# A change to a kernel

A Trainium2 kernel in raw Bass. Each change is traced through the code before it is run; then its result is given, and at the end why.

## The inputs

The reference program's inputs, by name, type and shape:

~~~text
L0_attn_u: float32 [4, 1024, 256]
L0_attn_Wq: float32 [256, 256]
L0_attn_bq: float32 [256]
L0_attn_Wk: float32 [256, 256]
L0_attn_bk: float32 [256]
L0_attn_Wv: float32 [256, 256]
L0_attn_bv: float32 [256]
L0_attn_ssm_k_kernel: float32 [256, 512]
L0_attn_ssm_k_D: float32 [256]
L0_attn_ssm_kernel: float32 [32, 512]
L0_attn_D: float32 [32]
L0_attn_Wo: float32 [256, 256]
L0_attn_bo: float32 [256]
L0_ffn_Wr: float32 [256, 8]
L0_ffn_W1: float32 [8, 256, 1024]
L0_ffn_W2: float32 [8, 1024, 256]
L0_c: float32 [4, 256]
L0_wmod: float32 [256, 1536]
~~~

## The kernel

This version passes the check below. Parts that the changes do not touch are left out, as marked.

~~~python
from contextlib import ExitStack, contextmanager
import numpy as np
import concourse.bass as bass
from concourse import mybir
ALU = mybir.AluOpType
ACT = mybir.ActivationFunctionType
AX = mybir.AxisListType
F32 = mybir.dt.float32
I32 = mybir.dt.int32
U32 = mybir.dt.uint32
F32R = mybir.dt.float32r
P = 128
B, L, D = 4, 1024, 256
TB = L // P
TILES = B * TB
DC = D // P
# ... lines 17 to 31 left out
E, F, TOPK = 8, 1024, 2
TOKENS = B * L
CAP = -(-TOKENS * TOPK * 5 // (4 * E))
SLOTS = E * CAP
FC = F // P
BLOCKS = CAP // P
# ... lines 38 to 45 left out
OUT_ROWS = TOKENS + CAP
# ... lines 47 to 50 left out
FIRST, PAIR, LAST = range(GROUPS), range(GROUPS, 3 * GROUPS), range(GROUPS, 2 * GROUPS)
PIECE = 512
PIECES = 2 * DC * F // PIECE
PIECES_OF = tuple(tuple(range(PIECES * g // GROUPS, PIECES * (g + 1) // GROUPS)) for g in range(GROUPS))
PIECES_OF_FIRST = ((),) + tuple(tuple(range(PIECES * g // (GROUPS - 1), PIECES * (g + 1) // (GROUPS - 1)))
                                for g in range(GROUPS - 1))
PASSES = ((0, 0), (0, 1), (1, 0))
ROUNDS = 5
BITS = 30
# ... lines 60 to 65 left out
def constants():
    block, parity, sample = np.meshgrid(np.arange(CT // 2), np.arange(2), np.arange(P), indexing="ij")
    t = (block * 2 * P + sample * 2 + parity).reshape(HALF, 1)
    m = np.arange(HALF // 2)[None, :]
    angle = 2 * np.pi * ((2 * m + 1) * t % (4 * HALF)) / (4 * HALF)
    forward = np.concatenate([np.cos(angle), -np.sin(angle)], axis=1).astype(np.float32)
    p = np.arange(P)
    same = (p[:, None] // 16) == (p[None, :] // 16)
    token = (np.arange(B)[None, None, :] * L + np.arange(TB)[None, :, None] * P + p[:, None, None]).reshape(P, TILES)
    code = np.where(token < HALF_ROWS, token - HALF_ROWS, token - HALF_ROWS + 1)
    trash = TOKENS + (np.arange(LISTS)[None, :] % BLOCKS) * P + p[:, None] - HALF_ROWS
    table = np.concatenate([np.tile(np.arange(1, P + 1), (P, 1)), np.tile(np.arange(LISTS), (P, 1)), code, trash], axis=1)
    return {
        "dft": forward,
        "idft": np.ascontiguousarray(forward.T),
        "ident": np.eye(P, dtype=np.float32),
# ... lines 82 to 88 stand in the diff
    }
class Chain:
    def __init__(self, eng, sem):
        self.eng, self.sem, self.base, self.n = eng, sem, 0, 0
    def link(self, instruction):
        self.n += 1
        instruction.then_inc(self.sem, 1)
        self.eng.wait_ge(self.sem, self.base + self.n)
    @contextmanager
    def loop(self, times, per):
        start = self.base + self.n
        with self.eng.Fori(0, times) as i:
            self.base, self.n = i * per + start, 0
            yield i
            assert self.n == per, (self.n, per)
        self.base, self.n = start + times * per, 0
def adaln_block(nc, u, w_qkv, b_all, k_taps, kD, ssm, sD, w_out, Wr, W1, W2, cT, wmod, K, out):
    with ExitStack() as ctx:
        def sb(name, shape, dt=F32):
            return ctx.enter_context(nc.sbuf_tensor(name, shape, dt))
        def sem(name):
            return ctx.enter_context(nc.semaphore(name))
        qkv = sb("qkv", [P, TILES, WIDE])
        qkv_at = nc.sbuf_base - 4 * TILES * WIDE
        arena = sb("arena", [P, ARENA])
# ... lines 114 to 116 left out
        ps = ctx.enter_context(nc.psum_tensor("ps", [P, 8, BANK], F32))
        def parts(name, start, shape):
            size = int(np.prod(shape[1:]))
# ... lines 120 to 130 left out
        wmod_a = region(T0 + 1024, DC * 2 * D).rearrange("p (c n) -> p c n", c=DC)
        wmod_b = region(IT, DC * 4 * D).rearrange("p (c n) -> p c n", c=DC)
# ... lines 133 to 159 left out
        mod_d = region(R2, 4096).rearrange("p (b m d) -> p b m d", b=B, m=4)
        x_again = [region(FT + 2048 * i, 2048).rearrange("p (t d) -> p t d", t=TB) for i in range(2)]
        yT = region(IT, 2048).rearrange("p (c t) -> p c t", c=DC)
        h2T = [region(start, 2048).rearrange("p (c t) -> p c t", c=DC) for start in (R1, R1 + 2048, IT + 2048, IT)]
# ... lines 164 to 170 left out
        gate_l = region(T0, 256)
# ... lines 172 to 177 left out
        junk = [region(T0 + start, 256) for start in (1792, 3072, 3328)]
# ... lines 179 to 196 left out
        w1_parts = [parts(f"w1_{i}", start, [P, DC * F]) for i, start in enumerate((R1, IT))]
# ... lines 198 to 200 left out
        xeT_parts = [[arena_r[:, R2 + 1024 * (2 * a + dc) + 256:R2 + 1024 * (2 * a + dc) + 768] for dc in range(DC)]
# ... lines 202 to 205 left out
        ident = sb("ident_sb", [P, P])
        group_ones = sb("group_ones_sb", [P, P])
        group_before = sb("group_before_sb", [P, P])
        sign = sb("sign_sb", [P, 2])
        eps = sb("eps", [P, 1])
        unread = sb("unread", [P, 1])
        c_sb = sb("c_sb", [P, DC, B])
        c_exp = sb("c_exp", [P, DC, B])
        siluT = sb("siluT", [P, DC, B])
        modT = sb("modT", [P, 4, DC, B])
        stats = sb("stats", [P, TB, 6])
        mean_var = sb("mean_var", [P, TB, 2])
        std = sb("std", [P, TB])
# ... lines 219 to 232 stand in the diff
        before = sb("before", [P, 1])
        mod_dram = nc.dram_tensor("mod_scratch", [B, 4 * D], F32)
        ssm_dram = nc.dram_tensor("ssm_scratch", [HEADS, PAD], F32)
        row_dram = nc.dram_tensor("row_scratch", [TOKENS, ROW], F32)
        chain_v, chain_g = sem("vector_chain"), sem("gpsimd_chain")
        idle_set, x_half_in, var_half, std_half, shift_half, h_half, wmod_late_in = (
            sem(n) for n in ("idle_set", "x_half_in", "var_half", "std_half", "shift_half", "h_half", "wmod_late_in"))
        consts_in, c_in, w_qkv_in, kk_in, kD_in, ssm_in, wmod_in, bias_in, dft_in, idft_in = (
            sem(n) for n in ("consts_in", "c_in", "w_qkv_in", "kk_in", "kD_in", "ssm_in", "wmod_in",
                             "bias_in", "dft_in", "idft_in"))
        eps_set, exp_c, siluT_ready, modT_psum, modT_ready, mod_psum, mod_read, mod_ready, mod_out = (
            sem(n) for n in ("eps_set", "exp_c", "siluT_ready", "modT_psum", "modT_ready", "mod_psum", "mod_read",
                             "mod_ready", "mod_out"))
        ident_in, wo_in = sem("ident_in"), sem("wo_in")
        kkT_ready, kk_spec_psum, ssm_ready, ssm_out = (
            sem(n) for n in ("kkT_ready",
                             "kk_spec_psum", "ssm_ready", "ssm_out"))
        kk_copied, taps_ready = sem("kk_copied"), sem("taps_ready")
        x_in = [sem(f"x_in{i}") for i in range(2)]
        w_qkv_high, w_qkv_low, h_full_ready, hT_low = (
            sem(n) for n in ("w_qkv_high", "w_qkv_low", "h_full_ready", "hT_low"))
        var_ready, std_ready, x_shift_ready, h_ready, hT_psum, hT_high, qkv_psum, qkv_ready = (
            sem(n) for n in ("var_ready", "std_ready", "x_shift_ready", "h_ready", "hT_psum", "hT_high", "qkv_psum",
                             "qkv_ready"))
        spec_psum, spec_ready, parity_used, conv_psum, conv_ready = (
            sem(n) for n in ("spec_psum", "spec_ready", "parity_used", "conv_psum", "conv_ready"))
        k_turned = [sem(f"k_turned{i}") for i in range(2)]
        fold_ready = [sem(f"fold_ready{parity}") for parity in range(2)]
        toep_in = [sem(f"toep_in{i}") for i in range(2)]
        toep_high, toep_low, kv_ready, kv_high, kv_low, mix_psum, mix_read, mod_d_in = (
            sem(n) for n in ("toep_high", "toep_low", "kv_ready", "kv_high", "kv_low", "mix_psum", "mix_read", "mod_d_in"))
        x_again_in = [sem(f"x_again_in{i}") for i in range(2)]
        wo_ready, head_summed, yT_psum, yT_ready, attn_psum, x2_ready, var2_ready, std2_ready = (
# ... lines 266 to 273 stand in the diff
            sem(n) for n in ("centred", "exp_done", "gate_ready", "gateT_psum", "count_ready",
                             "count_psum", "slots_ready", "slotT_psum"))
        w_high, w_low, xeT_high, xeT_low, hid_high, hid_low = (
            sem(n) for n in ("w_high", "w_low", "xeT_high", "xeT_low", "hid_high", "hid_low"))
        waited, table_in, gates_out, rows_out, x2_out = (
            sem(n) for n in ("waited", "table_in", "gates_out", "rows_out", "x2_out"))
        mark_psum, mark_copied = sem("mark_psum"), sem("mark_copied")
        lanes_ready, codes_ready, code_psum, rest_copied, from_ready, to_ready = (
            sem(n) for n in ("lanes_ready", "codes_ready", "code_psum", "rest_copied", "from_ready", "to_ready"))
        w_in = [sem(f"w_in{i}") for i in range(2)]
        xe_in = [sem(f"xe_in{g}") for g in range(GROUPS)]
        xeT_psum, hid_psum, ye_psum, ye_part, ye_sum, ye_ready = (
            sem(n) for n in ("xeT_psum", "hid_psum", "ye_psum", "ye_part", "ye_sum", "ye_ready"))
        added = [sem(f"added{i}") for i in range(RING)]
        modT_ps = ps[:, 0, 0:4 * DC * B].rearrange("p (m c b) -> p m c b", m=4, c=DC)
        tile_view = qkv[:, :, :].rearrange("p (t b) n -> p t b n", b=B)
        def rows_of(b, lo, hi):
            return tile_view[:, :, bass.ds(b, 1), lo:hi].rearrange("p t o n -> p t (o n)")
        def mod_of(table, b, m, shape):
            return table[:, bass.ds(b, 1), m, :].to_broadcast(shape)
        ALL = [P, TB, D]
# ... lines 295 to 297 left out
        def backwards(v):
            last = v[:, v.shape[1] - 1:v.shape[1]]
            return bass.AP(last.tensor, last.offset, [last.ap[0], [-1, v.shape[1]]])
# ... lines 301 to 311 left out
        def join_parities(dst, src):
            even, odd = (parity_tiles(src, o) for o in range(2))
            nc.vector.tensor_tensor(dst[:, 0:JR // 2], even, odd, ALU.add)
            return nc.vector.tensor_tensor(dst[:, JR // 2:JR], even, odd, ALU.subtract)
# ... lines 316 to 321 left out
        def turned_half(link):
            nc.vector.scalar_tensor_tensor(s_re[:, :, 1], s_im[:, :, 0], sign[:, 1:2], s_re[:, :, 1], ALU.mult, ALU.add)
# ... lines 324 to 347 left out
        def w_piece(q, part, piece):
            if piece >= PIECES // 2:
                f = 2 * (piece - PIECES // 2)
                return w2_parts[q][:, part, f:f + 2]
            return w1_parts[q][part][:, PIECE * piece:PIECE * piece + PIECE].rearrange("p (s f) -> p s f", f=D)
        def raw_piece(q, piece):
            return w_raw[q][:, 2 * piece:2 * piece + 2]
# ... lines 355 to 359 left out
        def _(sp):
# ... lines 361 to 365 left out
            sp.dma_start(ident[:], K["ident"]).then_inc(ident_in, 16)
            sp.dma_start(wqkvT, w_qkv.rearrange("(c p) n -> p c n", p=P)).then_inc(w_qkv_in, 16)
            sp.dma_start(x_buf[1], u_tiles[1]).then_inc(x_in[1], 16)
            sp.dma_start(bias, b_all.to_broadcast([P, 4 * D])).then_inc(bias_in, 16)
# ... lines 370 to 388 left out
            def load_toeplitz(h):
                shifted = bass.AP(ssm_dram, h * PAD, [[1, P], [1, TOEP]])
# ... lines 391 to 395 left out
            for unit in range(UNITS):
                e = slice(2 * D + columns(unit).start, 2 * D + columns(unit).stop)
                for parity in range(2):
                    sp.wait_ge(conv_ready, CT * unit + CT + (parity + 1) * CT // 2)
                    for half in range(2):
                        sp.dma_start(tile_view[parity::2, half::2, unit // 2, e],
# ... lines 402 to 406 left out
            for h in range(HEADS):
# ... lines 408 to 410 left out
                if h == 1:
                    sp.dma_start(woT, w_out.rearrange("(c p) n -> p c n", p=P)).then_inc(wo_in, 16)
                    for b in range(B):
                        sp.dma_start(mod_d[:, b].rearrange("p m d -> p (m d)"),
                                     mod_dram[b:b + 1, :].to_broadcast([P, 4 * D])).then_inc(mod_d_in, 16)
                if h == 3:
                    sp.wait_ge(mod_d_in, 16 * B)
                if 4 <= h < 4 + B:
                    sp.dma_start(row_tiles[h - 4, :, :, 0:D],
                                 mod_d[:, h - 4, 3:4, :].to_broadcast(ALL)).then_inc(gates_out, 16)
# ... lines 421 to 423 left out
            def load_weights(e, q):
                for c in range(DC):
# ... lines 426 to 429 left out
            for b in range(B):
                sp.wait_ge(x2_ready, b + 1)
                if b + 2 < B:
                    sp.dma_start(x_again[b % 2], u_tiles[b + 2]).then_inc(x_again_in[b % 2], 16)
                if b == 2:
                    sp.wait_ge(yT_psum, 4 * B)
                    load_weights(0, 0)
                sp.dma_start(out_tiles[b], tile_view[:, :, b, D:2 * D]).then_inc(x2_out, 16)
            for b in range(B):
                if b == 0:
# ... lines 440 to 446 stand in the diff
            for e in range(2, E):
                sp.wait_ge(w_low, PIECES * (e - 1))
                load_weights(e, e % 2)
        @block.gpsimd
        def _(pool):
            chain = Chain(pool, chain_g)
            chain.link(nc.gpsimd.memset(ssm_pad[0:HEADS, :], 0.0))
            pool.dma_start(ssm_pad[0:HEADS, P:P + TAPS], ssm).then_inc(ssm_in, 16)
            pool.dma_start(sD_sb[:], sD.rearrange("(h o) -> h o", o=1)).then_inc(ssm_in, 16)
            pool.dma_start(kD_row[0:1, :], kD.rearrange("(o d) -> o d", o=1)).then_inc(kD_in, 16)
            pool.wait_ge(ssm_in, 32)
            nc.gpsimd.tensor_tensor(ssm_pad[0:HEADS, TOEP - 1:TOEP], ssm_pad[0:HEADS, TOEP - 1:TOEP], sD_sb[:],
                                    ALU.add).then_inc(ssm_ready, 2)
            pool.wait_ge(w_qkv_high, 1)
            nc.gpsimd.tensor_tensor(wqkv_parts[0][1][:], wqkvT[:, 0], wqkv_parts[0][0][:].bitcast(F32),
                                    ALU.subtract).then_inc(w_qkv_low, 1)
            for b in range(B):
                for g in range(4):
                    high, low = (hT_parts[b % 2][a][:, g % 2, g // 2 * BANK:(g // 2 + 1) * BANK] for a in range(2))
                    pool.wait_ge(hT_high, 4 * b + g + 1)
                    nc.gpsimd.tensor_tensor(low, h_full[g % 2], high.bitcast(F32), ALU.subtract).then_inc(hT_low, 1)
                    if b == 0 and g == 1:
                        pool.wait_ge(kk_in, 16)
                        pool.wait_ge(kD_in, 16)
                        nc.gpsimd.tensor_tensor(kkT[0:1, 0, :], kkT[0:1, 0, :], kD_row[0:1, :], ALU.add).then_inc(kkT_ready, 1)
            with pool.Fori(0, HEADS // 2) as hh:
                for s in range(2):
                    h = hh * 2 + s
                    pool.wait_ge(toep_high, h + 1)
                    nc.gpsimd.tensor_tensor(toep_parts[s][1][:], backwards(toep_raw[s]), toep_parts[s][0][:].bitcast(F32),
                                            ALU.subtract).then_inc(toep_low, 1)
                    for g in range(4):
                        pool.wait_ge(kv_high, 4 * h + g + 1)
                        quarter = slice(512 * g, 512 * g + 512)
                        nc.gpsimd.tensor_tensor(kv_parts[s][1][:, quarter], kv_flat[s][:, quarter],
                                                kv_parts[s][0][:, quarter].bitcast(F32), ALU.subtract).then_inc(kv_low, 1)
            def weights_low(e, pieces):
                q = e % 2
                for piece in pieces:
                    pool.wait_ge(w_high, PIECES * e + piece + 1)
                    nc.gpsimd.tensor_tensor(w_piece(q, 1, piece), raw_piece(q, piece), w_piece(q, 0, piece).bitcast(F32),
                                            ALU.subtract).then_inc(w_low, 1)
            def gather(e, g):
                for j in range(FIRST_BLOCK[g], FIRST_BLOCK[g] + NB[g]):
                    column = e * BLOCKS + j
                    nc.gpsimd.indirect_dma_start(
                        qkv[:, 16 + j, D:WIDE], None, row_dram[:, :],
                        bass.IndirectOffsetOnAxis(ap=from_row[:, column:column + 1], axis=0)).then_inc(xe_in[g], 16)
            def add_rows(e, g):
                for j in range(FIRST_BLOCK[g], FIRST_BLOCK[g] + NB[g]):
                    column = e * BLOCKS + j
                    pool.wait_ge(ye_ready, column + 1)
                    if j == 0 and e >= 1:
                        for i in range(RING):
                            pool.wait_ge(added[i], 16 * len(range(i, column, RING)))
# ... lines 502 to 507 stand in the diff
            for g in range(GROUPS):
                gather(0, g)
            pool.wait_ge(x2_out, 16 * B)
            pool.wait_ge(to_ready, 1)
            for e in range(E):
                for g in range(GROUPS):
                    if e + 1 < E:
                        weights_low(e + 1, (PIECES_OF if e else PIECES_OF_FIRST)[g])
                    add_rows(e, g)
# ... lines 517 to 524 left out
        def _(act):
            def copy(dst, src):
                return nc.scalar.activation(dst, src, ACT.Copy)
# ... lines 528 to 530 left out
            nc.scalar.activation(unread[:], eps[:], ACT.Sqrt)
# ... lines 532 to 537 left out
            def normalize_x(b):
                act.wait_ge(var_ready, b + 1)
                first = TB // 2 if b == 0 else 0
                nc.scalar.activation(std[:, first:TB], mean_var[:, first:TB, 1], ACT.Sqrt, bias=eps[:]).then_inc(std_ready, 1)
                act.wait_ge(x_shift_ready, b + 1)
                scaled_rows(b, range(first, TB)).then_inc(h_ready, 1)
            def h_high(b, pieces=range(4)):
                for g in pieces:
                    half, dc = g // 2, g % 2
                    act.wait_ge(h_full_ready, 4 * b + g + 1)
                    copy(hT_parts[b % 2][0][:, dc, half * BANK:(half + 1) * BANK], h_full[g % 2]).then_inc(hT_high, 1)
            act.wait_ge(var_half, 1)
            nc.scalar.activation(std[:, 0:TB // 2], mean_var[:, 0:TB // 2, 1], ACT.Sqrt, bias=eps[:]).then_inc(std_half, 1)
# ... lines 551 to 553 left out
            for dc in range(DC):
                copy(wqkv_parts[dc][0][:], wqkvT[:, dc]).then_inc(w_qkv_high, 1)
# ... lines 556 to 568 left out
            def spec_out(unit):
                if unit >= 2:
                    act.wait_ge(parity_used, unit - 1)
                for j in range(JP):
                    act.wait_ge(spec_psum, JP * unit + j + 1)
                    copy(spectrum_of(unit)[:, 2 * j:2 * j + 2],
                         ps[:, j].rearrange("p (o h e) -> p o h e", o=2, h=2)).then_inc(spec_ready, 1)
            def conv_out(unit):
                for i, c in enumerate(BY_PARITY):
# ... lines 578 to 580 left out
                    copy(k_stage[:, c::CT, columns(unit)],
# ... lines 582 to 591 left out
            with act.Fori(0, HEADS // 2) as hh:
                for s in range(2):
# ... lines 594 to 596 left out
                    copy(toep_parts[s][0][:], backwards(toep_raw[s])).then_inc(toep_high, 1)
                    for g in range(4):
                        act.wait_ge(kv_ready, 4 * h + g + 1)
                        quarter = slice(512 * g, 512 * g + 512)
                        copy(kv_parts[s][0][:, quarter], kv_flat[s][:, quarter]).then_inc(kv_high, 1)
            def y_turned(b):
                for g in range(4):
                    act.wait_ge(yT_psum, 4 * b + g + 1)
                    copy(yT[:, g // 2, (g % 2) * BANK:(g % 2 + 1) * BANK], ps[:, g % 2]).then_inc(yT_ready, 1)
            def normalize(b):
                act.wait_ge(var2_ready, b + 1)
                nc.scalar.activation(std[:], mean_var[:, :, 1], ACT.Sqrt, bias=eps[:]).then_inc(std2_ready, 1)
                act.wait_ge(shift_ready, b + 1)
                for half in range(2):
                    for t in range(half * TB // 2, (half + 1) * TB // 2):
                        last = nc.scalar.activation(tile_view[:, t, b, 2 * D:3 * D], tile_view[:, t, b, D:2 * D], ACT.Identity,
                                                    scale=std[:, t:t + 1], bias=shift[:, t:t + 1])
                    last.then_inc(norm2_ready, 1)
            def h2_turned(b):
                for g in range(4):
                    half, dc = g // 2, g % 2
                    act.wait_ge(h2T_psum, 4 * b + g + 1)
                    nc.scalar.activation(h2T[b][:, dc, half * BANK:(half + 1) * BANK], ps[:, 2 + g % 2], ACT.Identity,
                                         scale=modT[:, 3, dc, b:b + 1], bias=modT[:, 1, dc, b:b + 1]).then_inc(h2T_ready, 1)
            def exponentials(b):
# ... lines 622 to 632 stand in the diff
            y_turned(1)
            normalize(0)
            for b in range(B):
                h2_turned(b)
                if b + 2 < B:
                    y_turned(b + 2)
                if b + 1 < B:
                    normalize(b + 1)
                if b + 2 < B:
                    exponentials(b)
            def weights_high(e, q, pieces):
                for piece in pieces:
# ... lines 645 to 655 stand in the diff
            def turned(n):
                for dc in range(DC):
                    act.wait_ge(xeT_psum, n + 1)
                    copy(xeT_parts[0][dc], ps[:, 6 + dc]).then_inc(xeT_high, 1)
            def groups(pair, ks):
                for k in ks:
                    e, g, n, kb, local = at(pair, k)
                    width = NB[g] * P
                    for f in range(FC):
                        act.wait_ge(hid_psum, FC * n + f + 1)
# ... lines 666 to 669 left out
                    if ks is not LAST:
                        kk = k // GROUPS + 1
                        pieces = (PIECES_OF_FIRST if ks is FIRST else PIECES_OF)[g]
                        if pieces and pieces[0] == 0:
                            act.wait_ge(w_in[kk % 2], 48 * (pair + kk // 2 + 1))
                        weights_high(e + 1, kk % 2, pieces)
                    for t in range(NB[g]):
# ... lines 677 to 680 left out
                        nc.scalar.activation(y_sb[i], ps[:, 4 + (local + t) % 2, D:2 * D], ACT.Copy,
                                             scale=prob_rows[:, FIRST_BLOCK[g] + t, bass.ds(e, 1)]).then_inc(ye_part, 1)
# ... lines 683 to 688 left out
        def _(dve):
            chain = Chain(dve, chain_v)
            link = chain.link
            def tt(o, a, b_, op):
                return nc.vector.tensor_tensor(o, a, b_, op)
# ... lines 694 to 700 left out
            def finish_stats(b):
# ... lines 702 to 710 left out
                nc.vector.scalar_tensor_tensor(shift[:, first:TB], mean_var[:, first:TB, 0], -1.0, std[:, first:TB],
                                               ALU.mult, ALU.mult).then_inc(x_shift_ready, 1)
                dve.wait_ge(x_shift_ready, b + 1)
            def first_half_stats():
# ... lines 715 to 724 left out
                nc.vector.scalar_tensor_tensor(shift[:, 0:TB // 2], mean_var[:, 0:TB // 2, 0], -1.0, std[:, 0:TB // 2],
                                               ALU.mult, ALU.mult).then_inc(shift_half, 1)
                dve.wait_ge(shift_half, 1)
            def h_rows(b, pieces=range(4)):
                for g in pieces:
                    dc = g % 2
# ... lines 731 to 733 left out
                    nc.vector.tensor_scalar(h_full[g % 2], ps[:, g], modT[:, 2, dc, b:b + 1], modT[:, 0, dc, b:b + 1],
                                            ALU.mult, ALU.add).then_inc(h_full_ready, 1)
# ... lines 736 to 760 left out
            def qkv_rows(b, t):
                dve.wait_ge(qkv_psum, TB * b + t + 1)
                bank = 4 + 2 * (t % 2)
                tt(qkv[:, t * B + b, 0:3 * D], ps[:, bank:bank + 2].rearrange("p a n -> p (a n)")[:, 0:3 * D], bias[:, 0:3 * D],
                   ALU.add).then_inc(qkv_ready, 1)
# ... lines 766 to 801 left out
            nc.vector.memset(eps[:], EPS).then_inc(eps_set, 1)
# ... lines 803 to 805 left out
            tt(siluT[:], c_sb[:], c_exp[:], ALU.mult).then_inc(siluT_ready, 1)
# ... lines 807 to 817 left out
            tt(wqkv_parts[1][1][:], wqkvT[:, 1], wqkv_parts[1][0][:].bitcast(F32), ALU.subtract).then_inc(w_qkv_low, 1)
# ... lines 819 to 867 left out
            def products(h, s):
                for g in range(4):
# ... lines 870 to 872 left out
                    tt(kv_buf[s][:, tiles], k_i, v_j, ALU.mult).then_inc(kv_ready, 1)
            def gate_and_sum(h, s):
                for g in range(4):
# ... lines 876 to 878 left out
                    tt(qy[g], ps[:, 4 * s + g].rearrange("p (t j i) -> p t j i", t=8, i=NJ), q_i,
                       ALU.mult).then_inc(mix_read, 1)
                    dve.wait_ge(mix_read, 4 * h + g + 1 + 8)
                    dve.sem_inc(waited, 1)
                    nc.vector.tensor_reduce(qkv[:, tiles, bass.ds(h * NJ, NJ)],
                                            qy[g], AX.X, ALU.add).then_inc(head_summed, 1)
# ... lines 885 to 897 left out
            dve.wait_ge(mod_d_in, 16 * B)
            dve.wait_ge(wo_in, 16)
            tt(bo_gated, bias[:, 3 * D:4 * D].unsqueeze(1).to_broadcast([P, B, D]), mod_d[:, :, 0, :], ALU.mult).then_inc(bo_ready, 1)
            gate_and_sum(HEADS - 2, 0)
            for b in range(B):
                tt(wo_gated[:, b], woT, mod_d[:, b, 0:1, :].to_broadcast([P, DC, D]), ALU.mult).then_inc(wo_ready, 1)
            gate_and_sum(HEADS - 1, 1)
            def add_bias(b):
                dve.wait_ge(bo_ready, 1)
                dve.wait_ge(x_again_in[b % 2], 16 * (b // 2 + 1))
                tt(x_again[b % 2], x_again[b % 2], bo_gated[:, b:b + 1, :].to_broadcast(ALL), ALU.add).then_inc(x_ready, 1)
            def residual(b):
# ... lines 910 to 912 left out
                tt(rows_of(b, D, 2 * D), att, x_again[b % 2], ALU.add).then_inc(x2_ready, 1)
                dve.wait_ge(x2_ready, b + 1)
                if b >= 1:
                    dve.wait_ge(norm2_ready, 2 * b)
# ... lines 917 to 925 left out
                nc.vector.scalar_tensor_tensor(shift[:], mean_var[:, :, 0], -1.0, std[:], ALU.mult, ALU.mult).then_inc(shift_ready, 1)
                dve.wait_ge(shift_ready, b + 1)
# ... lines 928 to 930 left out
            def centre_logits(b):
                row, greatest = of_row(logits, b), of_row(row_max, b)
                dve.wait_ge(logit_psum, b + 1)
                nc.vector.tensor_copy(row, ps[:, LOGIT_BANK[b], 0:TB * E].rearrange("p (t e) -> p t e", t=TB)).then_inc(logit_ready, 1)
                dve.wait_ge(logit_ready, b + 1)
                link(nc.vector.tensor_reduce(greatest, row, AX.X, ALU.max))
                tt(row, row, greatest.unsqueeze(2).to_broadcast(ROUTES), ALU.subtract).then_inc(centred, 1)
            def choose_experts(b):
                prob, total, lower = of_row(probs, b), of_row(row_sum, b), of_row(row_max, b)
                dve.wait_ge(exp_done, b + 1)
                link(nc.vector.tensor_reduce(total, prob, AX.X, ALU.add))
                link(nc.vector.reciprocal(total, total))
                link(tt(prob, prob, total.unsqueeze(2).to_broadcast(ROUTES), ALU.mult))
# ... lines 944 to 951 left out
                ids = expert_id[:].unsqueeze(1).to_broadcast(ROUTES)
                for which, op in ((lower, ALU.min), (total, ALU.max)):
                    last = tt(which, index[:, :, 0], index[:, :, 1], op)
                link(last)
                for which, mask in ((lower, first), (total, second)):
                    last = tt(of_row(mask, b), ids, which.unsqueeze(2).to_broadcast(ROUTES), ALU.is_equal)
                link(last)
                gate, mark = of_row(picked, b), of_row(routed, b)
                link(tt(mark, of_row(first, b), of_row(second, b), ALU.add))
                link(tt(gate, prob, mark, ALU.mult))
                link(nc.vector.tensor_scalar_add(mark, mark, -1.0))
                for r in range(2):
                    last = tt(gate_cols[:, r, :, b].rearrange("p e q -> p q e"), gate[:, r::2], mark[:, r::2], ALU.add)
# ... lines 965 to 967 left out
            residual(0)
            residual(1)
            for b in range(B):
                if b == B - 1:
                    choose_experts(b - 1)
                if b + 2 < B:
                    add_bias(b + 2)
                centre_logits(b)
                if b + 2 < B:
# ... lines 977 to 1010 stand in the diff
            link(nc.vector.tensor_copy(before[:], ps[:, 1, 0:1]))
            link(nc.vector.scalar_tensor_tensor(rank, scan, before[:], is_eq, ALU.add, ALU.subtract))
            link(nc.vector.scalar_tensor_tensor(rank, rank, need[:], is_eq, ALU.is_lt, ALU.mult))
            link(tt(keep, is_gt, rank, ALU.add))
            link(nc.vector.tensor_tensor_scan(scan, ones_l, keep, 0.0, ALU.mult, ALU.add))
            nc.vector.tensor_copy(row_total[:], scan[:, 255:256]).then_inc(count_ready, 1)
            dve.wait_ge(count_psum, BITS // 2 + 3)
            link(nc.vector.tensor_scalar(before[:], ps[:, 1, 0:1], slot_base[:], None, ALU.add))
            nc.vector.scalar_tensor_tensor(rank, scan, before[:], keep, ALU.add, ALU.mult).then_inc(slots_ready, 1)
# ... lines 1020 to 1025 left out
            link(tt(chosen, slot_t.unsqueeze(1).to_broadcast([P, 2, TILES, E]), both, ALU.mult))
            link(nc.vector.tensor_reduce(slot, chosen, AX.X, ALU.add))
            link(nc.vector.tensor_scalar(slot_hi, slot, 1.0 / P, -(P + 1) / 2 / P, ALU.mult, ALU.add))
            link(nc.vector.tensor_scalar_add(slot_hi, slot_hi, MAGIC))
            link(nc.vector.tensor_scalar_add(slot_hi, slot_hi, -MAGIC))
            link(nc.vector.scalar_tensor_tensor(slot_lo, slot_hi, -float(P), slot, ALU.mult, ALU.add))
            dve.wait_ge(table_in, 16)
            def mark_codes(dst, r, lo, hi):
                shape = [P, TILES, hi - lo]
                link(tt(dst, block_id[:, lo:hi].unsqueeze(1).to_broadcast(shape), slot_hi[:, r].unsqueeze(2).to_broadcast(shape),
                        ALU.is_equal))
                tt(dst, dst.bitcast(F32), code.unsqueeze(2).to_broadcast(shape), ALU.mult).then_inc(codes_ready, 1)
            def mark_lanes(r, c):
                if r:
                    dst, shape = lane_second[:, 4 * c:4 * c + 4], [P, 4, 2, P]
                    lanes = lane.unsqueeze(1).unsqueeze(1).to_broadcast(shape)
                    slots = slot_lo[:, 1, 8 * c:8 * c + 8].rearrange("p (t o) -> p t o", o=2).unsqueeze(3).to_broadcast(shape)
                else:
                    dst, shape = lane_first[:, 8 * c:8 * c + 8], [P, 8, P]
                    lanes = lane.unsqueeze(1).to_broadcast(shape)
                    slots = slot_lo[:, 0, 8 * c:8 * c + 8].unsqueeze(2).to_broadcast(shape)
                tt(dst, lanes, slots, ALU.is_equal).then_inc(lanes_ready, 1)
            def row_numbers(v, lo, hi):
                late, none = after_half[:, lo:hi], unused[:, lo:hi]
                nc.vector.tensor_scalar(late, v, 0.0, -1.0, ALU.is_gt, ALU.mult)
                link(nc.vector.scalar_tensor_tensor(none, v, 0.0, trash[:, lo:hi], ALU.is_equal, ALU.mult))
# ... lines 1052 to 1071 stand in the diff
                for dc in range(DC):
                    dve.wait_ge(xeT_high, DC * n + dc + 1)
                    tt(xeT_parts[1][dc], ps[:, 6 + dc], xeT_parts[0][dc].bitcast(F32), ALU.subtract).then_inc(xeT_low, 1)
            def second_choices():
                mark_codes(code_of[1], 1, BLOCKS, LISTS)
            def rest_of_rows():
                dve.wait_ge(code_psum, 3)
                dve.wait_ge(rest_copied, 1)
                link(tt(code_rest[:, 0:REST], code_rest[:, 0:REST], ps[:, 3, 0:REST], ALU.add))
                row_numbers(code_rest[:, 0:REST], BLOCKS, LISTS)
            def groups(pair, ks):
                for k in ks:
                    e, g, n, kb, local = at(pair, k)
                    width = NB[g] * P
                    for f in range(FC):
                        dve.wait_ge(hid_high, FC * n + f + 1)
                        nc.vector.scalar_tensor_tensor(hid_parts[1][:, BANK * f:BANK * f + width], ps[:, f % 4, 0:width], 0.0,
                                                       hid_parts[0][:, BANK * f:BANK * f + width].bitcast(F32),
                                                       ALU.max, ALU.subtract).then_inc(hid_low, 1)
# ... lines 1091 to 1094 left out
                    for t in range(NB[g]):
                        i, block = (local + t) % RING, FIRST_BLOCK[g] + t
                        dve.wait_ge(ye_part, kb + t + 1)
                        nc.vector.scalar_tensor_tensor(y_sb[i], ps[:, 4 + (local + t) % 2, 0:D], prob_rows[:, block, bass.ds(e, 1)],
                                                       y_sb[i], ALU.mult, ALU.add).then_inc(ye_sum, 1)
                        dve.wait_ge(ye_sum, kb + t + 1)
                        tt(y_sb[i], y_sb[i], gate_rows[:, block], ALU.mult).then_inc(ye_ready, 1)
# ... lines 1102 to 1109 left out
        def _(pe):
# ... lines 1111 to 1116 left out
            def modulation_columns(i, w, lo):
                for dc in range(DC):
                    for c in range(DC):
                        last = mm(modT_ps[:, i, dc], w[:, c, lo + dc * P:lo + (dc + 1) * P], siluT[:, c, :],
                                  start=c == 0, stop=c == DC - 1)
# ... lines 1122 to 1145 left out
            def h_transposes(b, pieces=range(4)):
# ... lines 1147 to 1154 left out
                for g in pieces:
                    half, dc = g // 2, g % 2
# ... lines 1157 to 1257 left out
            def y_transposes(b):
                for g in range(4):
# ... lines 1260 to 1264 left out
                    for t in range(4):
                        tb = (g % 2) * 4 + t
                        last = transpose(ps[:, g % 2, t * P:(t + 1) * P],
                                         tile_view[:, tb, b, (g // 2) * P:(g // 2 + 1) * P], ident[:])
                    last.then_inc(yT_psum, 1)
            def attention_out(b):
# ... lines 1271 to 1276 left out
                for tb in range(TB):
                    for cc in range(DC):
                        last = mm(ps[:, 4 + tb // 2, (tb % 2) * D:(tb % 2 + 1) * D], yT[:, cc, tb * P:(tb + 1) * P],
                                  wo_gated[:, b, cc, :], start=cc == 0, stop=cc == DC - 1)
                last.then_inc(attn_psum, 1)
            def h2_transposes(b):
                if 1 <= b < B - 1:
                    pe.wait_ge(logit_ready, b)
                for g in range(4):
                    half, dc = g // 2, g % 2
                    if dc == 0:
                        pe.wait_ge(norm2_ready, 2 * b + half + 1)
                    if g >= 2:
                        pe.wait_ge(h2T_ready, 4 * b + g - 1)
                    for t in range(4):
                        last = transpose(ps[:, 2 + g % 2, t * P:(t + 1) * P],
                                         tile_view[:, half * 4 + t, b, 2 * D + dc * P:2 * D + (dc + 1) * P], ident[:])
                    last.then_inc(h2T_psum, 1)
            def router(b):
                for tb in range(TB):
                    if tb % 4 == 0:
                        pe.wait_ge(h2T_ready, 4 * b + tb // 2 + 2)
                    for cc in range(DC):
                        last = mm(ps[:, LOGIT_BANK[b], tb * E:(tb + 1) * E], h2T[b][:, cc, tb * P:(tb + 1) * P], wr_sb[:, cc, :],
                                  start=cc == 0, stop=cc == DC - 1)
                last.then_inc(logit_psum, 1)
            for b in range(2):
                y_transposes(b)
                attention_out(b)
            for b in range(B):
                h2_transposes(b)
                if b + 2 < B:
                    y_transposes(b + 2)
                router(b)
                if b + 2 < B:
                    attention_out(b + 2)
            pe.wait_ge(gate_ready, B)
            for par in range(2):
# ... lines 1315 to 1335 stand in the diff
                pe.wait_ge(count_ready, BITS // 2 + n)
                mm(ps[:, 1, 0:1], group_before[:], row_total[:], start=True, stop=True).then_inc(count_psum, 1)
            pe.wait_ge(slots_ready, 1)
            for par in range(2):
                last = transpose(ps[:, 2, par * P:(par + 1) * P], rank[:, par * P:(par + 1) * P], ident[:])
            last.then_inc(slotT_psum, 1)
            def mark_rows(bank, codes, lanes, width, by_chunk):
                for t in range(TILES):
                    if by_chunk and t % 8 == 0:
# ... lines 1345 to 1347 left out
            def mark_rows_turned(k, bank, codes, width, by_chunk):
# ... lines 1349 to 1354 left out
                transpose(ps[:, bank, 2 * P:2 * P + width], turned_marks[k][0:width, :], ident[0:width, 0:width]).then_inc(code_psum, 1)
# ... lines 1356 to 1361 left out
            def transpose_rows(e, g):
                pe.wait_ge(xe_in[g], 16 * NB[g] * (e + 1))
                for dc in range(DC):
                    for t in range(NB[g]):
                        last = transpose(ps[:, 6 + dc, t * P:(t + 1) * P],
                                         x_rows[:, FIRST_BLOCK[g] + t, dc * P:(dc + 1) * P], ident[:])
                last.then_inc(xeT_psum, 1)
            def groups(pair, ks):
                for k in ks:
                    e, g, n, kb, local = at(pair, k)
                    q, width = k // GROUPS % 2, NB[g] * P
                    if g == 0:
                        pe.wait_ge(w_low, PIECES * (e + 1) - (PIECES // 2 if ks is FIRST else 0))
                    pe.wait_ge(xeT_low, DC * (n + 1))
                    for f in range(FC):
# ... lines 1377 to 1380 left out
                        for dc in range(DC):
                            for i, (a, x) in enumerate(PASSES):
                                last = mm(ps[:, f % 4, 0:width], w1_parts[q][a][:, dc * F + f * P:dc * F + (f + 1) * P],
                                          xeT_parts[x][dc][:, 0:width],
                                          start=dc == 0 and i == 0, stop=dc == DC - 1 and i == 2)
# ... lines 1386 to 1388 left out
                    if ks is FIRST and g == 0:
                        pe.wait_ge(w_low, PIECES)
# ... lines 1391 to 1410 left out
def kernel(**inputs):
# ... lines 1412 to 1433 left out
    for name, a in laid_out.items():
        a = np.ascontiguousarray(a)
        arrays[f"in_{name}"] = a
        args.append(nc.dram_tensor(f"in_{name}", a.shape, mybir.dt.from_np(a.dtype), kind="ExternalInput").ap())
# ... lines 1438 to 1444 left out
~~~

## The check

Each version is built for the chip and then run in the instruction-level simulator with its race detector on. The run must end, and the outputs must be finite and agree with the reference within bounds. A version can fail by a data race, a semaphore race, a deadlock, NaN or inf, wrong values, a read of memory that it has not written, or a refusal by the build. The simulator fills memory that was never written with NaN and refuses most reads of bytes that still belong to an earlier tile. The race detector takes semaphore waits and drains, with what follows from them, as order. Queue order serves between TensorE's matmuls and transposes, except in the row-tile case below; on another engine it does not order a compute instruction's write after an earlier compute instruction's read, whatever the distance. It also counts as data races, when nothing orders them, two engines on one PSUM bank and 32-partition quadrant, reads included; two matmuls from different row tiles of one tiling mode into one bank and quadrant; and two Pool instructions in which different Q7 cores both read or both write the same 16 partitions, the cores being counted from each operand's start partition. A wait on an engine's compute instruction covers its earlier compute instructions. Most reads of SBUF or PSUM bytes last written under another tensor's name are refused, padding included.

## Change 1, to the kernel above

~~~diff
--- before.py
+++ after.py
@@ -82,7 +82,7 @@
         "sign": np.stack([1.0 - 2.0 * (p % 2), 2.0 * (p % 2) - 1.0], 1).astype(np.float32),
         "group_ones": same.astype(np.float32),
         "group_before": (same & (p[:, None] < p[None, :])).astype(np.float32),
-        "digit_int": np.tile(np.append(4 ** np.arange(BITS // 2 - 1, -1, -1)[:, None] * np.arange(1, 4), [0, 0, 0]).astype(np.int32), (P, 1)),
+        "digit_int": np.tile(np.append(4 ** np.arange(BITS // 2 - 1, -1, -1)[:, None] * np.arange(4), [0] * 4).astype(np.int32), (P, 1)),
         "expert_id": np.tile(np.arange(E, dtype=np.float32), (P, 1)),
         "slot_base": ((p // 16) * CAP).astype(np.float32)[:, None],
         "table": table.astype(np.float32),
@@ -219,14 +219,12 @@
         shift = sb("shift", [P, TB])
         wr_sb = sb("wr_sb", [P, DC, E])
         sD_sb = sb("sD_sb", [HEADS, 1])
-        digit_int = sb("digit_int_sb", [P, 3 * BITS // 2 + 3], I32)
-        reached = sb("reached", [P, 3])
+        digit_int = sb("digit_int_sb", [P, 4 * (BITS // 2 + 1)], I32)
+        reached = sb("reached", [P, 4, 4])
         expert_id = sb("expert_id_sb", [P, E])
         slot_base = sb("slot_base_sb", [P, 1])
-        theta = sb("theta", [P, 1], I32)
-        base = sb("base", [P, 3], I32)
-        cand = sb("cand", [P, 3], I32)
-        accepted = sb("accepted", [P, 1], I32)
+        cand = sb("cand", [P, 4], I32)
+        next_cand = sb("next_cand", [P, 4, 4], I32)
         count = sb("count", [P, 4], F32R)
         need = sb("need", [P, 1])
         row_total = sb("row_total", [P, 1])
@@ -266,8 +264,8 @@
             sem(n) for n in ("wo_ready", "head_summed", "yT_psum", "yT_ready", "attn_psum", "x2_ready",
                              "var2_ready", "std2_ready"))
         bo_ready, x_ready = sem("bo_ready"), sem("x_ready")
-        shift_ready, norm2_ready, h2_psum, h2_ready, h2T_psum, h2T_ready, logit_psum, logit_ready = (
-            sem(n) for n in ("shift_ready", "norm2_ready", "h2_psum", "h2_ready", "h2T_psum", "h2T_ready",
+        shift_ready, norm2_ready, h2_ready, h2T_psum, h2T_ready, logit_psum, logit_ready = (
+            sem(n) for n in ("shift_ready", "norm2_ready", "h2_ready", "h2T_psum", "h2T_ready",
                              "logit_psum", "logit_ready"))
         ones_ready = sem("ones_ready")
         centred, exp_done, gate_ready, gateT_psum, count_ready, count_psum, slots_ready, slotT_psum = (
@@ -440,7 +438,7 @@
                     sp.wait_ge(attn_psum, B)
                     sp.dma_start(table, K["table"]).then_inc(table_in, 16)
                 sp.wait_ge(gate_ready, b + 1)
-                sp.wait_ge(h2_ready, 4 * b + 4)
+                sp.wait_ge(h2_ready, b + 1)
                 sp.dma_start(row_tiles[b, :, :, D:ROW], tile_view[:, :, b, 2 * D:WIDE]).then_inc(rows_out, 16)
             sp.wait_ge(code_psum, 3)
             load_weights(1, 1)
@@ -502,6 +500,16 @@
                     nc.gpsimd.indirect_dma_start(
                         out[:, :], bass.IndirectOffsetOnAxis(ap=to_row[:, column:column + 1], axis=0),
                         y_sb[column % RING], None, compute_op=ALU.add).then_inc(added[column % RING], 16)
+            def h2_rows(b):
+                rows = tile_view[:, :, b, 2 * D:3 * D]
+                pool.wait_ge(norm2_ready, 2 * b + 2)
+                pool.wait_ge(h2T_psum, 4 * b + 4)
+                chain.link(nc.gpsimd.tensor_tensor(rows, rows, mod_d[:, b, 2:3, :].to_broadcast(ALL), ALU.mult))
+                nc.gpsimd.tensor_tensor(rows, rows, mod_d[:, b, 1:2, :].to_broadcast(ALL), ALU.add).then_inc(h2_ready, 1)
+            pool.wait_ge(mod_d_in, 16 * B)
+            for b in range(B):
+                h2_rows(b)
+            weights_low(0, range(PIECES))
             pool.wait_ge(gates_out, 16 * B)
             pool.wait_ge(rows_out, 16 * B)
             pool.wait_ge(from_ready, 1)
@@ -622,11 +630,6 @@
                 act.wait_ge(centred, b + 1)
                 of_row = [v.rearrange("p (t b) e -> p t b e", b=B)[:, :, b] for v in (probs, logits)]
                 nc.scalar.activation(*of_row, ACT.Exp).then_inc(exp_done, 1)
-            def h2_rows(b):
-                for m in range(4):
-                    act.wait_ge(h2_psum, 4 * b + m + 1)
-                    copy(tile_view[:, 2 * m:2 * m + 2, b, 2 * D:3 * D],
-                         ps[:, 6 + m % 2].rearrange("p (t d) -> p t d", t=2)).then_inc(h2_ready, 1)
             act.wait_ge(consts_in, 16 * 7)
             copy(group_ones_r, group_ones[:]).then_inc(ones_ready, 1)
             y_turned(0)
@@ -645,11 +648,10 @@
                     copy(w_piece(q, 0, piece), raw_piece(q, piece)).then_inc(w_high, 1)
             for b in (B - 2, B - 1):
                 exponentials(b)
-            for b in range(B):
-                h2_rows(b)
             act.wait_ge(w_in[0], 48)
             act.wait_ge(x2_ready, B)
             weights_high(0, 0, range(PIECES))
+            act.wait_ge(h2_ready, B)
             for k, width in enumerate((BLOCKS, REST)):
                 act.wait_ge(mark_psum, k + 1)
                 copy(turned_marks[k][0:width, :], ps[0:width, 4 + k, 0:P]).then_inc(mark_copied, 1)
@@ -977,34 +979,31 @@
                     residual(b + 2)
                     choose_experts(b)
             choose_experts(B - 1)
-            nc.vector.tensor_copy(count[:, 3:4], eps[:])
-            nc.vector.memset(theta[:], 0)
             nc.vector.memset(ones_l, 1.0)
-            nc.vector.memset(accepted[:], 0)
-            nc.vector.tensor_copy(base[:], digit_int[:, 0:3])
+            nc.vector.tensor_scalar(count[:, 0:1], slot_base[:], 0.0, float(CAP), ALU.mult, ALU.add)
+            nc.vector.tensor_copy(cand[:], digit_int[:, 0:4])
             dve.wait_ge(gateT_psum, 1)
             link(nc.vector.tensor_copy(gate_l, ps[:, 0, 0:256]))
-            with chain.loop(BITS // 2 // ROUNDS, 4 * ROUNDS) as turn:
+            SQUARE = [P, 4, 4]
+            with chain.loop(BITS // 2 // ROUNDS, 2 * ROUNDS) as turn:
                 for i in range(ROUNDS):
                     n = turn * ROUNDS + i
-                    link(tt(cand[:], base[:], accepted[:].to_broadcast([P, 3]), ALU.bitwise_or))
-                    for d in range(3):
-                        last = nc.vector.tensor_scalar(junk[d], gate_l, cand[:, d:d + 1].bitcast(F32), None, ALU.is_ge, ALU.add,
+                    for d in range(1, 4):
+                        last = nc.vector.tensor_scalar(junk[d - 1], gate_l, cand[:, d:d + 1].bitcast(F32), None, ALU.is_ge, ALU.add,
                                                        accum_out=count[:, d:d + 1])
                     last.then_inc(count_ready, 1)
-                    link(tt(theta[:], theta[:], accepted[:], ALU.bitwise_or))
-                    tt(base[:], theta[:].to_broadcast([P, 3]), digit_int[:, bass.ds(n * 3 + 3, 3)], ALU.bitwise_or)
+                    tt(next_cand[:], cand[:].unsqueeze(1).to_broadcast(SQUARE),
+                       digit_int[:, bass.ds(n * 4 + 4, 4)].unsqueeze(2).to_broadcast(SQUARE), ALU.bitwise_or)
                     dve.wait_ge(count_psum, n + 1)
-                    link(nc.vector.scalar_tensor_tensor(reached[:], ps[:, 1, 0:3], float(CAP), cand[:].bitcast(F32),
-                                                        ALU.is_ge, ALU.mult))
-                    link(nc.vector.tensor_reduce(accepted[:].bitcast(F32), reached[:], AX.X, ALU.max))
-            link(tt(theta[:], theta[:], accepted[:], ALU.bitwise_or))
-            th = theta[:].bitcast(F32)
+                    link(nc.vector.scalar_tensor_tensor(reached[:], ps[:, 1, 0:4].unsqueeze(1).to_broadcast(SQUARE), float(CAP),
+                                                        next_cand[:].bitcast(F32), ALU.is_ge, ALU.mult))
+                    link(nc.vector.tensor_reduce(cand[:].bitcast(F32), reached[:], AX.X, ALU.max))
+            th = cand[:, 0:1].bitcast(F32)
             nc.vector.tensor_scalar(is_gt, gate_l, th, None, ALU.is_gt, ALU.add,
-                                    accum_out=count[:, 0:1]).then_inc(count_ready, 1)
+                                    accum_out=count[:, 1:2]).then_inc(count_ready, 1)
             link(nc.vector.tensor_scalar(is_eq, gate_l, th, None, ALU.is_equal, ALU.add, accum_out=row_total[:]))
             dve.wait_ge(count_psum, BITS // 2 + 1)
-            link(nc.vector.tensor_scalar(need[:], ps[:, 1, 0:1], -1.0, float(CAP), ALU.mult, ALU.add))
+            link(nc.vector.tensor_scalar(need[:], ps[:, 1, 1:2], -1.0, float(CAP), ALU.mult, ALU.add))
             nc.vector.tensor_tensor_scan(scan, ones_l, is_eq, 0.0, ALU.mult, ALU.add).then_inc(count_ready, 1)
             dve.wait_ge(count_ready, BITS // 2 + 2)
             dve.wait_ge(count_psum, BITS // 2 + 2)
@@ -1052,20 +1051,14 @@
                 nc.vector.scalar_tensor_tensor(from_row[:, lo:hi], v, float(HALF_ROWS), late, ALU.add, ALU.add).then_inc(from_ready, 1)
                 link(tt(none, none, late, ALU.add))
                 nc.vector.scalar_tensor_tensor(to_row[:, lo:hi], v, float(HALF_ROWS), none, ALU.add, ALU.add).then_inc(to_ready, 1)
-            def weights_low(pieces):
-                for piece in pieces:
-                    dve.wait_ge(w_high, piece + 1)
-                    tt(w_piece(0, 1, piece), raw_piece(0, piece), w_piece(0, 0, piece).bitcast(F32), ALU.subtract).then_inc(w_low, 1)
             mark_codes(code_0, 0, 0, BLOCKS)
             for c in range(4):
                 mark_lanes(0, c)
-            weights_low(range(PIECES // 2))
             dve.wait_ge(code_psum, 1)
             row_numbers(ps[:, 4, 2 * P:2 * P + BLOCKS], 0, BLOCKS)
             mark_codes(code_of[0], 0, BLOCKS, LISTS)
             for c in range(4):
                 mark_lanes(1, c)
-            weights_low(range(PIECES // 2, PIECES))
             dve.wait_ge(code_psum, 2)
             nc.vector.tensor_copy(code_rest[:, 0:REST], ps[:, 5, 2 * P:2 * P + REST]).then_inc(rest_copied, 1)
             def turned(n):
@@ -1315,21 +1308,10 @@
                 cols = gate_cols[:, par].rearrange("p e b q -> p (e b q)")
                 last = transpose(ps[:, 0, par * P:(par + 1) * P], cols, ident[:])
             last.then_inc(gateT_psum, 1)
-            def rows_back(n):
-                b, m = n // 4, n % 4
-                if n >= 2:
-                    pe.wait_ge(h2_ready, n - 1)
-                for t in range(2):
-                    for dc in range(DC):
-                        last = transpose(ps[:, 6 + m % 2, t * D + dc * P:t * D + (dc + 1) * P],
-                                         h2T[b][:, dc, (2 * m + t) * P:(2 * m + t + 1) * P], ident[:])
-                last.then_inc(h2_psum, 1)
-            rows_back(0)
             pe.wait_ge(ones_ready, 1)
             for i in range(BITS // 2):
                 pe.wait_ge(count_ready, i + 1)
                 mm(ps[:, 1, 0:4], group_ones_r, count[:], start=True, stop=True).then_inc(count_psum, 1)
-                rows_back(i + 1)
             pe.wait_ge(count_ready, BITS // 2 + 1)
             mm(ps[:, 1, 0:4], group_ones_r, count[:], start=True, stop=True).then_inc(count_psum, 1)
             for n in (2, 3):
~~~

### Trace

1. Hunks in order.
 - `digit_int` becomes 16 rows of 4 int32 (64 columns), digits 0..3 and four trailing zeros.
 - SBUF: `reached` is [P,4,4], `cand` is [P,4], `next_cand` is [P,4,4]; `theta`, `base` and `accepted` go.
 - Semaphore `h2_psum` goes. SP waits `h2_ready` at `b + 1` instead of `4 * b + 4`.
 - Pool gains `h2_rows(b)`, which touches qkv columns 2D:3D and `mod_d`, and `weights_low(0, range(PIECES))`.
 - Act loses `h2_rows` and gains `act.wait_ge(h2_ready, B)`.
 - DVE: the threshold search is rewritten (`count`, `cand`, `next_cand`, `reached`, PSUM bank 1) and loses its `weights_low`.
 - PE loses `rows_back` (banks 6 and 7).

2. Constants. `4 ** k * arange(4)` has 15 rows, and 60 + 4 = 64 values. The buffer is `4 * (BITS // 2 + 1)` = 64. The largest entry is 3·4^14 = 805306368, which fits int32. The dynamic slice `n * 4 + 4` runs from 4:8 at n=0, through 32:36 at n=7, to 60:64 at n=14. It stays in bounds, and the last slice is the zeros.

3. Search arithmetic. CAP = 4096·2·5/32 = 1280.
 - Initially `cand` = {0,1,2,3}·4^14. `count[:,0]` = slot_base·0 + 1280, so the group sum is 20480 and candidate 0 always passes `is_ge`. Columns 1..3 are counted by the `for d in range(1, 4)` loop.
 - `next_cand[j,d] = cand[d] | digit[j]`, and `reached[j,d]` is that value or 0. The max over d gives the greatest accepted prefix with next digit j.
 - At n=14 the digits are 0, so all four entries of `cand` become the threshold, and `th = cand[:, 0:1]` is right.
 - The largest pattern is 2^30 − 1, a finite fp32, so no NaN arises. If no candidate is reached the threshold stays 0, as before.
 The values are sound.

4. Final counts. `accum_out=count[:, 1:2]` pairs with `need` reading `ps[:, 1, 1:2]`. Overwriting `count[:,1]` follows `wait_ge(count_psum, 15)` from trip n=14, so PE has finished reading it. `before` later reads column 0 of a fresh `group_before` matmul. The columns agree.

5. Operand legality. `reached` takes one PSUM input, `ps[:, 1, 0:4]` broadcast to [P,4,4], and one SBUF input. The OR has int32 inputs and output. All operands start at partition 0. `bitcast(F32)` only alters the view. Nothing is refused here.

6. Ordering of the initial writes. `ones_l`, `count[:,0]` and `cand` are issued before `link(... gate_l ...)`. A wait on that instruction covers the earlier ones. PE's first `count` read follows `count_ready` 1, incremented by a still later DVE instruction. Closed.

7. One trip of the new loop, n=0:
 - three `tensor_scalar` instructions, the last with `.then_inc(count_ready, 1)`, giving count_ready = 1;
 - `tt(next_cand[:], ...)`, with no increment and no link;
 - `dve.wait_ge(count_psum, n + 1)`, i.e. 1;
 - `scalar_tensor_tensor(reached[:], ..., next_cand[:].bitcast(F32), ...)`.
 Does anything order the read of `next_cand` after its write? PE increments `count_psum` to 1 after `pe.wait_ge(count_ready, 1)`. That increment belongs to the third `tensor_scalar`, which precedes the `tt`. The wait therefore covers the counts and not the OR behind them. The link on the `reached` instruction waits only after that instruction has been issued, so it comes too late for its own input.

8. Could the old structure excuse it? The old unlinked `tt(base[:], ...)` was followed by a `scalar_tensor_tensor` that read `cand`, already linked. `base` was first read in the next trip, after two links that covered it. Moving the OR's result into the very next DVE instruction removes that cover. The Trainium skill's VectorE page says the drain after a Vector instruction does not make a same-engine read-after-write safe and that a semaphore does. The other dependent pairs printed here follow that: `scan` with count_ready 17 waited, `slot_hi`, `rank` and `total` all through `link`. A real PE round trip probably outlasts a 16-element OR, but duration is not an order that the detector takes.
 At n=7 the pattern is the same with `count_psum` at 8, and at n=14 with 15. All 15 trips leave the pair unordered.

9. The other hazards in the loop.
 - The `tt` reads `cand`, and the reduce later writes `cand`: the link on `reached` lies between and covers the `tt`.
 - The next trip's `tt` overwrites `next_cand` after the linked reader.
 - The `tensor_scalar` instructions read `cand` after the linked reduce. The chain count per trip is 2 links × ROUNDS = 10, equal to `2 * ROUNDS`.
 - Bank 1: PE rewrites it only after the next `count_ready`, which follows the linked PSUM read.
 Only the `next_cand` read is open.

10. Pool `h2_rows`. For b=0 it waits `norm2_ready` 2 (both Act halves) and `h2T_psum` 4 (all four groups of PE transposes of that batch). The multiply is linked, then the add reads its result. Both use the same partitions, so each core stays on its own 16. SP reads the rows after `h2_ready` b+1, incremented by the add. For b=3 the waits are 8 and 16, both reachable. Chain values run from 2 to 5 after the memset's 1. The operands are all in SBUF, so Pool may access them.

11. `mod_d` contents. Slot 0 gates attention, slot 3 goes to the gate rows, and slots 1 and 2 are taken here as shift and scale. The lines that build them, including whether 1 is already added to the scale, are left out. Every writer that may reuse R2 cannot be listed either. `xeT_parts`, which do lie in R2, are written only after gathers, which follow `rows_out` and hence all of `h2_ready`.

12. Weights. `weights_high(0, 0)` overwrites R1, where `h2T[0]` lies; `h2T[1]`, at R1 + 2048, is overwritten by Pool's low parts. With Act's `h2_rows` gone, is PE's router read finished? `exponentials(3)` waits `centred` 4, and `centre_logits(3)` waits `logit_psum` 4. That covers all router reads. Pool's low parts wait `w_high` piece+1, which inherits this. `w2_parts` addresses are left out.

13. Removed waits and deadlock. Pool now supplies the first PIECES increments of `w_low`, so PE's PIECES/2 and PIECES waits are met. Act's `weights_high(0,0)` needs no `h2_ready`, so Pool's weights can proceed. `h2_ready` totals 4, matching Act's B and SP's b+1. Removing `rows_back` leaves no waiter on `h2_psum`. No cycle appears in the printed lines.

14. Weighing. The arithmetic, the Pool handshakes and the semaphore totals hold on the printed lines. The `next_cand` read-after-write is unordered on every schedule and first occurs in the first search trip. Left-out R2 and scale details are lesser risks. The forecast is a data race reported on `next_cand` between the bitwise-or and the `scalar_tensor_tensor` on VectorE.

Verdict before the run: it fails with a data race (chance of passing: 12 in 100).

### Result

The version failed with a data race.

~~~text
RaceCondition: Single-core race (core 0)
READ(next_cand) without proper synchronization with prior op WRITE(next_cand) which is DVE instruction #883, but this READ is only synchronized with DVE instructions through #882.
Prior Instruction I-3407 : DVE TensorTensor out=[dt.int32@next_cand_set:[[16, 128], [1, 16]]] in=[dt.int32@cand_set:[[4, 128], [0, 4], [1, 4]], dt.int32@digit_int_sb_set:R[DVE_tmp_3416][[64, 128], [1, 4], [0, 4]]] op=AluOpType.bitwise_or 
Current Instruction I-3421 : DVE TensorScalarPtr wait:S[count_psum]>=R[DVE_tmp_3418] out=[dt.float32@reached_set:[[16, 128], [1, 16]]] in=[dt.float32@ps_set+512:[[4096, 128], [0, 4], [1, 4]], 1280, dt.float32@next_cand_set:[[16, 128], [1, 16]]] op0=AluOpType.is_ge reverse0=False op1=AluOpType.mult reverse1=False apply_transpose=False is_tensor_scalar_addr=False is_scalar_tensor_tensor=True is_tensor_tensor_scan=False negate_second_output=False  update:S[vector_chain]++1
~~~

## Trying a fix

Step 7 found this: instruction #883 is the `bitwise_or` writing `next_cand`, and the `count_psum` wait on I-3421 covers DVE only through #882, the third `tensor_scalar`. The repair must complete the OR before its reader issues: a `link`, with three links counted per round.

~~~diff
--- before.py
+++ after.py
@@ -986,5 +986,5 @@
             link(nc.vector.tensor_copy(gate_l, ps[:, 0, 0:256]))
             SQUARE = [P, 4, 4]
-            with chain.loop(BITS // 2 // ROUNDS, 2 * ROUNDS) as turn:
+            with chain.loop(BITS // 2 // ROUNDS, 3 * ROUNDS) as turn:
                 for i in range(ROUNDS):
                     n = turn * ROUNDS + i
@@ -993,6 +993,6 @@
                                                        accum_out=count[:, d:d + 1])
                     last.then_inc(count_ready, 1)
-                    tt(next_cand[:], cand[:].unsqueeze(1).to_broadcast(SQUARE),
-                       digit_int[:, bass.ds(n * 4 + 4, 4)].unsqueeze(2).to_broadcast(SQUARE), ALU.bitwise_or)
+                    link(tt(next_cand[:], cand[:].unsqueeze(1).to_broadcast(SQUARE),
+                            digit_int[:, bass.ds(n * 4 + 4, 4)].unsqueeze(2).to_broadcast(SQUARE), ALU.bitwise_or))
                     dve.wait_ge(count_psum, n + 1)
                     link(nc.vector.scalar_tensor_tensor(reached[:], ps[:, 1, 0:4].unsqueeze(1).to_broadcast(SQUARE), float(CAP),
~~~

The link makes DVE wait for the OR's own increment before `reached` is computed, in all 15 rounds. Each loop trip now has 15 links, matching `3 * ROUNDS`, so later chain values stay right. PE already has its `count_ready`, so no cycle arises. What remains is a second fault that this one hid: Pool's later reads of `mod_d`, the scale's contents, or left-out region overlaps. These weigh less than the closed race. Chance of passing: 81 in 100.

The patched version passed the check.

The pass confirms that the link orders `next_cand` and that 15 links per loop turn fit the chain; the patched version was not run on a chip. The patch cures the fault and keeps the change whole. The or is still issued after `count_ready`, so it can still overlap PE's matmul. Another place to mend is the or's position: issued before the three counts, it would be covered by the same `count_ready` without a link.

## Why change 1 failed

The deciding rule is from the Trainium skill's VectorE page: the drain does not make a same-engine read-after-write safe, while a semaphore does. In the old loop the unlinked write of `base` was read in the next trip, after the links on `reached` and `accepted`. Harm on a chip is unclear: the wait for a PE matmul gives the 16-element or time to finish but does not guarantee it.

The trace in hindsight. Step 7 decided it, and step 8 rightly showed why `base` had been protected in the old loop. Recounted, these hold: 15 trips, 10 links per loop turn before the patch, a group sum of 16·1280 = 20480, and a largest digit entry of 805306368.

Steps 11 and 12 left the `mod_d` scale contents, the R2 writers and the `w2_parts` addresses open as left-out lines. The pass of the patched version, which keeps all of those changes, settles them for the simulator only.

To carry over. When a restructured loop lets a VectorE instruction read what an earlier unlinked VectorE instruction wrote, check that an explicit drain stands between them, or that a wait between them follows from an increment of the writer or of a later VectorE compute instruction. A round trip through PE started by an earlier increment does not cover it.
